# Peeling the second trip of the attention loops on three engines, and dropping two buffer-reuse waits in the feed-forward stage

A Trainium2 kernel in raw Bass, reviewed for correctness before it was run.

## The reference

~~~python
import numpy as np
import jax
import jax.numpy as jnp
def _softmax(x, axis=-1):
    return jax.nn.softmax(x, axis=axis)
def _gelu(x):
    return jax.nn.gelu(x, approximate=True)
def _silu(x):
    return jax.nn.silu(x)
def _sigmoid(x):
    return jax.nn.sigmoid(x)
def _layernorm(x, axis=-1, eps=1e-05):
    m = jnp.mean(x, axis=axis, keepdims=True)
    v = jnp.var(x, axis=axis, keepdims=True)
    return (x - m) / jnp.sqrt(v + eps)
def _scatter_add(tgt, idx, src, axis=0):
    return tgt.at[idx].add(src)
def _segment_sum(src, seg, n):
    return jax.ops.segment_sum(src, seg, n)
kernel_name = 'mk_seq_preln_d1_jaxref_r8_9670b2'
def setup_inputs(seed: int=0):
    np.random.seed(seed)
    _w = jnp.asarray
    def _L0_attn_setup():
        import jax, jax.numpy as jnp
        import numpy as np
        from math import sqrt
        EMBED_DIM = 128
        NUM_HEADS = 16
        HEAD_DIM = EMBED_DIM // NUM_HEADS
        CAUSAL = True
        key = jax.random.key(seed)
        ks = jax.random.split(key, 5)
        B, S, E = (2, 256, EMBED_DIM)
        x = jax.random.normal(ks[0], (B, S, E), dtype=jnp.float32)
        scale = 1.0 / sqrt(E)
        Wq = jax.random.normal(ks[1], (E, E), dtype=jnp.float32) * scale
        Wk = jax.random.normal(ks[2], (E, E), dtype=jnp.float32) * scale
        Wv = jax.random.normal(ks[3], (E, E), dtype=jnp.float32) * scale
        Wo = jax.random.normal(ks[4], (E, E), dtype=jnp.float32) * scale
        return {'x': x, 'Wq': Wq, 'Wk': Wk, 'Wv': Wv, 'Wo': Wo}
    _L0_attn_in = _L0_attn_setup()
    def _L0_ffn_setup():
        import jax, jax.numpy as jnp
        import numpy as np
        DIM = 128
        DEPTH = 6
        HEADS = 16
        DIM_HEAD = 64
        WINDOW = 32
        INNER = HEADS * DIM_HEAD
        DIM_INNER = int(DIM * 4 * 2 / 3)
        QK_SCALE = 8.0
        def shift_tokens(t):
            a, s = jnp.split(t, 2, -1)
            s = jnp.pad(s, ((0, 0), (1, 0), (0, 0)))[:, :-1]
            return jnp.concatenate([a, s], -1)
        def l2norm(t):
            return t / jnp.maximum(jnp.linalg.norm(t, axis=-1, keepdims=True), 1e-12)
        def rotate_half(x):
            x1, x2 = jnp.split(x, 2, -1)
            return jnp.concatenate([-x2, x1], -1)
        def rotary_tables(n):
            half = jnp.arange(0, DIM_HEAD, 2, dtype=jnp.float32)
            inv_freq = 1.0 / 10000.0 ** (half / DIM_HEAD)
            t = jnp.arange(n, dtype=jnp.float32)
            freqs = t[:, None] * inv_freq[None, :]
            freqs = jnp.concatenate([freqs, freqs], -1)
            base_scale = (half + 0.4 * DIM_HEAD) / (1.4 * DIM_HEAD)
            power = (t - n // 2) / (WINDOW // 2)
            scale = base_scale[None, :] ** power[:, None]
            scale = jnp.concatenate([scale, scale], -1)
            return (freqs, scale)
        def local_attention(q, k, v):
            b, h, n, d = q.shape
            w = WINDOW
            nw = n // w
            bq = q.reshape(b, h, nw, w, d)
            bk = k.reshape(b, h, nw, w, d)
            bv = v.reshape(b, h, nw, w, d)
            def look(t):
                p = jnp.pad(t, ((0, 0), (0, 0), (1, 0), (0, 0), (0, 0)))
                return jnp.concatenate([p[:, :, :nw], p[:, :, 1:]], axis=3)
            bk2, bv2 = (look(bk), look(bv))
            seq = jnp.arange(n).reshape(nw, w)
            seq_p = jnp.pad(seq, ((1, 0), (0, 0)), constant_values=-1)
            jt = jnp.concatenate([seq_p[:nw], seq_p[1:]], axis=1)
            it = seq[:, :, None]
            jb = jt[:, None, :]
            mask = (it < jb) | (it > jb + w) | (jb == -1)
            sim = jnp.einsum('bhwie,bhwje->bhwij', bq, bk2) * QK_SCALE
            sim = jnp.where(mask, -jnp.finfo(sim.dtype).max, sim)
            attn = jax.nn.softmax(sim, -1)
            out = jnp.einsum('bhwij,bhwje->bhwie', attn, bv2)
            return out.reshape(b, h, n, d)
        def attn_layer(x, Wqkv, qs, ksc, Wo):
            b, n, _ = x.shape
            qkv = x @ Wqkv
            q, k, v = jnp.split(qkv, 3, -1)
            sh = lambda t: t.reshape(b, n, HEADS, DIM_HEAD).transpose(0, 2, 1, 3)
            q, k, v = (sh(q), sh(k), sh(v))
            q = l2norm(q) * qs
            k = l2norm(k) * ksc
            freqs, scale = rotary_tables(n)
            cos, sin = (jnp.cos(freqs), jnp.sin(freqs))
            q = q * cos * scale + rotate_half(q) * sin * scale
            inv = 1.0 / scale
            k = k * cos * inv + rotate_half(k) * sin * inv
            out = local_attention(q, k, v)
            out = out.transpose(0, 2, 1, 3).reshape(b, n, INNER)
            return out @ Wo
        def ffn_layer(x, g, bln, W1, b1, W2, b2):
            mu = x.mean(-1, keepdims=True)
            var = ((x - mu) ** 2).mean(-1, keepdims=True)
            xn = (x - mu) / jnp.sqrt(var + 1e-05) * g + bln
            hg = xn @ W1 + b1
            a, gate = jnp.split(hg, 2, -1)
            return a * jax.nn.gelu(gate, approximate=False) @ W2 + b2
        key = jax.random.key(seed)
        ks = jax.random.split(key, 8)
        B, N = (2, 256)
        init = lambda k, shape: jax.random.normal(k, shape, jnp.float32) * 0.02
        return {'x': jax.random.normal(ks[0], (B, N, DIM), jnp.float32), 'Wqkv': init(ks[1], (DEPTH, DIM, 3 * INNER)), 'q_scale': jnp.ones((DEPTH, DIM_HEAD), jnp.float32), 'k_scale': jnp.ones((DEPTH, DIM_HEAD), jnp.float32), 'Wo': init(ks[2], (DEPTH, INNER, DIM)), 'ln_g': jnp.ones((DEPTH, DIM), jnp.float32), 'ln_b': jnp.zeros((DEPTH, DIM), jnp.float32), 'W1': init(ks[3], (DEPTH, DIM, 2 * DIM_INNER)), 'b1': jnp.zeros((DEPTH, 2 * DIM_INNER), jnp.float32), 'W2': init(ks[4], (DEPTH, DIM_INNER, DIM)), 'b2': jnp.zeros((DEPTH, DIM), jnp.float32)}
    _L0_ffn_in = _L0_ffn_setup()
    _d = {'L0_attn_x': _L0_attn_in['x'], 'L0_attn_Wq': _L0_attn_in['Wq'], 'L0_attn_Wk': _L0_attn_in['Wk'], 'L0_attn_Wv': _L0_attn_in['Wv'], 'L0_attn_Wo': _L0_attn_in['Wo'], 'L0_ffn_Wqkv': _L0_ffn_in['Wqkv'], 'L0_ffn_q_scale': _L0_ffn_in['q_scale'], 'L0_ffn_k_scale': _L0_ffn_in['k_scale'], 'L0_ffn_Wo': _L0_ffn_in['Wo'], 'L0_ffn_ln_g': _L0_ffn_in['ln_g'], 'L0_ffn_ln_b': _L0_ffn_in['ln_b'], 'L0_ffn_W1': _L0_ffn_in['W1'], 'L0_ffn_b1': _L0_ffn_in['b1'], 'L0_ffn_W2': _L0_ffn_in['W2'], 'L0_ffn_b2': _L0_ffn_in['b2']}
    _x0 = _d['L0_attn_x']
    _d['L0_attn_x'] = jax.random.normal(jax.random.fold_in(jax.random.key(seed), 1), (16, 256, 128), dtype=_x0.dtype)
    del _x0
    return _d
def reference(L0_attn_x, L0_attn_Wq, L0_attn_Wk, L0_attn_Wv, L0_attn_Wo, L0_ffn_Wqkv, L0_ffn_q_scale, L0_ffn_k_scale, L0_ffn_Wo, L0_ffn_ln_g, L0_ffn_ln_b, L0_ffn_W1, L0_ffn_b1, L0_ffn_W2, L0_ffn_b2):
    def _L0_attn_ref(x, Wq, Wk, Wv, Wo):
        import jax, jax.numpy as jnp
        import numpy as np
        from math import sqrt
        EMBED_DIM = 128
        NUM_HEADS = 16
        HEAD_DIM = EMBED_DIM // NUM_HEADS
        CAUSAL = True
        B, S, E = x.shape
        H, D = (NUM_HEADS, HEAD_DIM)
        def proj(W):
            y = jnp.einsum('bse,fe->bsf', x, W)
            return y.reshape(B, S, H, D).transpose(0, 2, 1, 3)
        q, k, v = (proj(Wq), proj(Wk), proj(Wv))
        scores = jnp.einsum('bhsd,bhtd->bhst', q, k)
        if CAUSAL:
            mask = jnp.triu(jnp.ones((S, S), dtype=bool), k=1)
            scores = jnp.where(mask, -jnp.inf, scores)
        attn = jax.nn.softmax(scores / sqrt(D), axis=-1)
        out = jnp.einsum('bhst,bhtd->bhsd', attn, v)
        out = out.transpose(0, 2, 1, 3).reshape(B, S, E)
        return jnp.einsum('bse,fe->bsf', out, Wo)
    def _L0_ffn_ref(x, Wqkv, q_scale, k_scale, Wo, ln_g, ln_b, W1, b1, W2, b2):
        import jax, jax.numpy as jnp
        import numpy as np
        DIM = 128
        DEPTH = 6
        HEADS = 16
        DIM_HEAD = 64
        WINDOW = 32
        INNER = HEADS * DIM_HEAD
        DIM_INNER = int(DIM * 4 * 2 / 3)
        QK_SCALE = 8.0
        def shift_tokens(t):
            a, s = jnp.split(t, 2, -1)
            s = jnp.pad(s, ((0, 0), (1, 0), (0, 0)))[:, :-1]
            return jnp.concatenate([a, s], -1)
        def l2norm(t):
            return t / jnp.maximum(jnp.linalg.norm(t, axis=-1, keepdims=True), 1e-12)
        def rotate_half(x):
            x1, x2 = jnp.split(x, 2, -1)
            return jnp.concatenate([-x2, x1], -1)
        def rotary_tables(n):
            half = jnp.arange(0, DIM_HEAD, 2, dtype=jnp.float32)
            inv_freq = 1.0 / 10000.0 ** (half / DIM_HEAD)
            t = jnp.arange(n, dtype=jnp.float32)
            freqs = t[:, None] * inv_freq[None, :]
            freqs = jnp.concatenate([freqs, freqs], -1)
            base_scale = (half + 0.4 * DIM_HEAD) / (1.4 * DIM_HEAD)
            power = (t - n // 2) / (WINDOW // 2)
            scale = base_scale[None, :] ** power[:, None]
            scale = jnp.concatenate([scale, scale], -1)
            return (freqs, scale)
        def local_attention(q, k, v):
            b, h, n, d = q.shape
            w = WINDOW
            nw = n // w
            bq = q.reshape(b, h, nw, w, d)
            bk = k.reshape(b, h, nw, w, d)
            bv = v.reshape(b, h, nw, w, d)
            def look(t):
                p = jnp.pad(t, ((0, 0), (0, 0), (1, 0), (0, 0), (0, 0)))
                return jnp.concatenate([p[:, :, :nw], p[:, :, 1:]], axis=3)
            bk2, bv2 = (look(bk), look(bv))
            seq = jnp.arange(n).reshape(nw, w)
            seq_p = jnp.pad(seq, ((1, 0), (0, 0)), constant_values=-1)
            jt = jnp.concatenate([seq_p[:nw], seq_p[1:]], axis=1)
            it = seq[:, :, None]
            jb = jt[:, None, :]
            mask = (it < jb) | (it > jb + w) | (jb == -1)
            sim = jnp.einsum('bhwie,bhwje->bhwij', bq, bk2) * QK_SCALE
            sim = jnp.where(mask, -jnp.finfo(sim.dtype).max, sim)
            attn = jax.nn.softmax(sim, -1)
            out = jnp.einsum('bhwij,bhwje->bhwie', attn, bv2)
            return out.reshape(b, h, n, d)
        def attn_layer(x, Wqkv, qs, ksc, Wo):
            b, n, _ = x.shape
            qkv = x @ Wqkv
            q, k, v = jnp.split(qkv, 3, -1)
            sh = lambda t: t.reshape(b, n, HEADS, DIM_HEAD).transpose(0, 2, 1, 3)
            q, k, v = (sh(q), sh(k), sh(v))
            q = l2norm(q) * qs
            k = l2norm(k) * ksc
            freqs, scale = rotary_tables(n)
            cos, sin = (jnp.cos(freqs), jnp.sin(freqs))
            q = q * cos * scale + rotate_half(q) * sin * scale
            inv = 1.0 / scale
            k = k * cos * inv + rotate_half(k) * sin * inv
            out = local_attention(q, k, v)
            out = out.transpose(0, 2, 1, 3).reshape(b, n, INNER)
            return out @ Wo
        def ffn_layer(x, g, bln, W1, b1, W2, b2):
            mu = x.mean(-1, keepdims=True)
            var = ((x - mu) ** 2).mean(-1, keepdims=True)
            xn = (x - mu) / jnp.sqrt(var + 1e-05) * g + bln
            hg = xn @ W1 + b1
            a, gate = jnp.split(hg, 2, -1)
            return a * jax.nn.gelu(gate, approximate=False) @ W2 + b2
        for i in range(DEPTH):
            x = attn_layer(shift_tokens(x), Wqkv[i], q_scale[i], k_scale[i], Wo[i]) + x
            x = ffn_layer(shift_tokens(x), ln_g[i], ln_b[i], W1[i], b1[i], W2[i], b2[i]) + x
        return x
    x = L0_attn_x
    x = x + _L0_attn_ref(_layernorm(x, axis=-1), L0_attn_Wq, L0_attn_Wk, L0_attn_Wv, L0_attn_Wo)
    x = x + _L0_ffn_ref(_layernorm(x, axis=-1), L0_ffn_Wqkv, L0_ffn_q_scale, L0_ffn_k_scale, L0_ffn_Wo, L0_ffn_ln_g, L0_ffn_ln_b, L0_ffn_W1, L0_ffn_b1, L0_ffn_W2, L0_ffn_b2)
    return x
_drawn_inputs = setup_inputs
def setup_inputs(seed=0):
    import zlib
    import numpy as np
    out = dict(_drawn_inputs(seed))
    spreads = {'L0_ffn_q_scale': (1.0, 0.6),
     'L0_ffn_k_scale': (1.0, 0.6),
     'L0_ffn_ln_g': (1.0, 0.6),
     'L0_ffn_ln_b': (0.0, 0.8),
     'L0_ffn_b1': (0.0, 0.8),
     'L0_ffn_b2': (0.0, 0.1)}
    factors = {'L0_ffn_W1': 3.694, 'L0_ffn_W2': 3.626}
    for name, (base, spread) in spreads.items():
        noise = np.random.default_rng([zlib.crc32(name.encode()), seed]).standard_normal(out[name].shape)
        drawn = base * np.exp(spread * noise) if base else spread * noise
        out[name] = jnp.asarray(drawn.astype(out[name].dtype))
    for name, factor in factors.items():
        out[name] = (out[name] * factor).astype(out[name].dtype)
    return out
~~~

## The kernel before

This version passed the check below.

Parts that the change does not touch are left out, as marked.

~~~python
from contextlib import ExitStack
import concourse.bass as bass
from concourse import mybir
F32 = mybir.dt.float32
BF16 = mybir.dt.bfloat16
ALU = mybir.AluOpType
ACT = mybir.ActivationFunctionType
AX = mybir.AxisListType
P = 128
SEQS, SEQ, DIM = 16, 256, 128
TILES = SEQ // P
HA, DA = 16, 8
DEPTH, HEADS, DH = 6, 16, 64
INNER = HEADS * DH
PAIRS = HEADS // 2
WIN = 32
NWIN = P // WIN
FF = int(DIM * 4 * 2 / 3)
FCH = [(c, min(P, FF - c)) for c in range(0, FF, P)]
NF = len(FCH)
QK_SCALE = 8.0
A_SCALE = 1.0 / float(DA) ** 0.5
EPS = 1e-5
NORM_FLOOR = 1e-12
TABLE_SET = "natural_log_exp_and_others"
# ... lines 26 to 32 left out
def build(nc, x_in, wq_t, wk_t, wv_t, wo_t, wqkv, q_scale, k_scale, wo2, ln_g, ln_b, w1, b1, w2, b2,
          c_ident, c_winmask, c_causal, c_headmask, c_rot, out):
    with ExitStack() as ctx:
        def sb(name, shape, dt=F32):
            return ctx.enter_context(nc.sbuf_tensor(name, shape, dt))
        def sem(name):
            return ctx.enter_context(nc.semaphore(name))
        ps = ctx.enter_context(nc.psum_tensor("ps", [P, 8, 512], F32))
# ... lines 41 to 60 left out
        SQ, QH = area1[:, 0, :], area1[:, 1, :]
        AQ = [area1[:, 2, :], sb("AQb", [P, 2048])[:, :]]
# ... lines 63 to 65 left out
        BQ = area2[:, 0:2048]
        V = area2[:, 2048:4096].rearrange("p (t n) -> p t n", t=TILES)
# ... lines 68 to 71 left out
        KM = area3[:, :].rearrange("p (h k) -> p h k", h=HA)
# ... lines 73 to 77 left out
        BD = sb("BD", [P, TILES, HEADS, P])
        BB = sb("BB", [P, HEADS, WIN])
# ... lines 80 to 85 left out
        G = sb("G", [P, NF, SEQ])
        H = sb("H", [P, NF, SEQ])
# ... lines 88 to 105 left out
        names = ("d_x d_wa d_c d_qkv d_qks d_wo d_ln d_ff d_out i_const i_zero i_pad i_dve i_pool "
# ... lines 107 to 109 left out
                 "s_aq s_ak s_bq s_bk s_rot s_tr s_te s_qe s_ke s_sc s_mx s_sub s_exp s_sum s_rl s_pn s_T s_bdc s_bdp "
                 "s_o s_oe s_ve s_wo s_r1 s_x2 s_x2e s_bk2 s_lnc s_lnr s_lnn s_ln s_xn s_xne s_h s_gl s_g s_y s_xc "
                 "s_tab s_fin s_exa")
        S = {n: sem(n) for n in names.split()}
        (d_x, d_wa, d_c, d_qkv, d_qks, d_wo, d_ln, d_ff, d_out, i_const, i_zero, i_pad, i_dve, i_pool,
# ... lines 115 to 118 left out
         s_bdc, s_bdp, s_o, s_oe, s_ve, s_wo, s_r1, s_x2, s_x2e, s_bk2, s_lnc, s_lnr, s_lnn, s_ln, s_xn, s_xne,
         s_h, s_gl, s_g, s_y, s_xc, s_tab, s_fin, s_exa) = [S[n] for n in names.split()]
        PJ = [ps[:, 0:2, :].rearrange("p a b -> p (a b)"), ps[:, 2:4, :].rearrange("p a b -> p (a b)")]
        SC = ps[:, 4:6, :]
        TR = [ps[:, 6, :], ps[:, 7, :]]
        N_CONST = 5
        N_WA = 7
        N_FF = 8
        block = ctx.enter_context(nc.Block())
        def stack_steps(eng, step):
            step(0, 0, True, False, False, 0)
            step(1, 1, True, True, False, 0)
            def layer_body(base, layer):
                with eng.Fori(0, SEQS - 2) as u:
                    n = eng.snap(base + u + 2)
                    step(n, u + 2, True, True, True, layer)
            with eng.Fori(0, DEPTH - 1) as L:
                layer_body(L * SEQS, L)
                step(eng.snap(L * SEQS + SEQS), 0, True, True, True, L)
# ... lines 138 to 147 left out
        def _(sp):
# ... lines 149 to 185 left out
            load_ff(0)
            with sp.Fori(0, DEPTH - 1) as L:
                sp.wait_ge(s_tab, 6 * L + 6)
                load_scales(L + 1)
# ... lines 190 to 194 left out
                load_ln(L + 1)
                sp.wait_ge(s_y, (L + 1) * SEQS)
                load_ff(L + 1)
            for q in range(4):
# ... lines 199 to 204 left out
        def _(pool):
# ... lines 206 to 220 left out
            spread_k(0)
            with pool.Fori(1, SEQS) as n:
                spread_k(pool.snap(n))
            pool.wait_ge(s_x, SEQS)
# ... lines 225 to 243 left out
            def rotate(n, t, j):
                T = 2 * n + t
# ... lines 246 to 252 left out
                pool.tensor_tensor(b4[:, :, h:DH], q4[:, :, 0:h], s4[:, :, h:DH], ALU.mult).then_inc((s_bq, s_bk)[j], 1)
                need(pool, (s_bq, s_bk)[j], 2 * T + 2)
                need(pool, (s_aq, s_ak)[j], T + 1)
                pool.tensor_tensor(AQ[t][:, col], AQ[t][:, col], BQ[:, col], ALU.add).then_inc(s_rot, 1)
            def normalise(n, t):
                T = 2 * n + t
                need(pool, s_rl, T + 1)
                p3 = Pr[:, t, :].rearrange("p (h k) -> p h k", h=HEADS)
                pool.tensor_tensor(p3, p3, lsum[:, 1, :].unsqueeze(2).broadcast_to([P, HEADS, 2 * WIN]),
                                   ALU.mult).then_inc(s_pn, 1)
            def step(n, u, head, mid, ffn, layer):
                if head:
                    if isinstance(u, int) and u == 0:
                        make_tables(0 if isinstance(n, int) else layer + 1)
                    stage_x(n, u)
                if mid:
                    normalise(n - 1, 1)
                if head:
                    rotate(n, 0, 0)
                    rotate(n, 0, 1)
                    rotate(n, 1, 0)
                    rotate(n, 1, 1)
                if mid:
                    keep_x2(n, u)
                if head:
                    normalise(n, 0)
            stack_steps(pool, step)
        @block.scalar
        def _(act):
            act.preload_act_table_set(TABLE_SET)
            def rsqrt_guess(n, ready, lsem, done):
                need(act, ready, 3 * n + 3)
                act.activation(lw[:, 1, :], lw[:, 0, :], ACT.Ln).then_inc(lsem, 1)
                need(act, lsem, 2 * n + 1)
                act.activation(lw[:, 2, :], lw[:, 1, :], ACT.Exp, scale=-0.5).then_inc(lsem, 1)
            def a_head(n):
                rsqrt_guess(n, a_lnc, a_lnr, a_lnr)
                need(act, a_xt, n + 1)
                need(act, a_v, n)
                act.activation(xhT[:, :], TR[0][:, 0:SEQ], ACT.Copy).then_inc(a_xe, 1)
                need(act, a_qk, n + 1)
                need(act, a_s, 4 * n)
                act.activation(AqT[:, :], TR[1][:, 0:SEQ], ACT.Copy).then_inc(a_qe, 1)
                need(act, a_km, n)
                act.activation(AkT[:, :], TR[1][:, SEQ:2 * SEQ], ACT.Copy).then_inc(a_ke, 1)
            def a_values(n):
                need(act, a_v, n + 1)
                need(act, a_pv, n)
                act.activation(Vp[:, :, :, 0:DA],
                               TR[0][:, 0:SEQ].rearrange("p (t h d) -> p t h d", t=TILES, d=DA), ACT.Copy).then_inc(a_ve, 1)
            def a_exp(n, g):
                if g == 0:
                    need(act, a_t, 12 * n)
                need(act, a_nm, 4 * n + g + 1)
                bank = 3 * (g % 2)
                for h in range(4 * g, 4 * g + 4):
                    k = h - 4 * g
                    act.activation(E0[:, h, :], ps[:, bank, k * P:(k + 1) * P], ACT.Exp,
                                   bias=nmx[:, 1, 0, h:h + 1], scale=A_SCALE)
                    last = act.activation(E1[:, h, :], ps[:, bank + 1 + k // 2, (k % 2) * SEQ:(k % 2 + 1) * SEQ], ACT.Exp,
                                          bias=nmx[:, 1, 1, h:h + 1], scale=A_SCALE)
                last.then_inc(a_e, 1)
            def x1_norm(n):
                rsqrt_guess(n, b_lnc, b_lnr, b_lnr)
            def a_step(n, head, mid):
                if mid:
                    for g in range(4):
                        a_exp(n - 1, g)
                if head:
                    a_head(n)
                if head:
                    a_values(n)
                if mid:
                    x1_norm(n - 1)
            act.wait_ge(i_zero, 2)
            a_step(0, True, False)
            with act.Fori(1, SEQS) as n:
                a_step(act.snap(n), True, True)
            a_step(SEQS, False, True)
            act.wait_ge(s_x, SEQS)
            act.wait_ge(i_zero, 6)
            def evac_shifted(dst, sem, n, tr):
                h = DIM // 2
                act.activation(dst[0:h, 0:SEQ], tr[0:h, 0:SEQ], ACT.Copy)
                act.activation(dst[h:DIM, 1:SEQ + 1], tr[h:DIM, 0:SEQ], ACT.Copy).then_inc(sem, 1)
            def x_evac(n):
                need(act, s_xt, n + 1)
                need(act, s_pv, 2 * n)
                evac_shifted(xsT, s_xe, n, TR[0])
            def exps(n, t):
                T = 2 * n + t
                need(act, s_sub, T + 1)
                act.activation(Pr[:, t, :], Pr[:, t, :], ACT.Exp).then_inc(s_exp, 1)
            def gelus(n):
                for c, (_, m) in enumerate(FCH):
                    need(act, s_h, 3 * n + c + 1)
                    if c == 0:
                        need(act, s_g, 3 * n)
                    act.activation(G[0:m, c, :], TR[(c + 1) % 2][0:m, SEQ:2 * SEQ], ACT.Gelu,
                                   bias=b1s[0:m, 1, c:c + 1]).then_inc(s_gl, 1)
            def squares(n, t):
                T = 2 * n + t
                need(act, s_pq, T + 1)
                need(act, s_rq, T)
                act.activation(SQ[:, 0:INNER], PJ[t * 0][:, :], ACT.Square).then_inc(s_sqq, 1)
                need(act, s_pk, T + 1)
                need(act, s_rk, T)
                act.activation(SQ[:, INNER:2 * INNER], PJ[1][:, :], ACT.Square).then_inc(s_sqk, 1)
            def norm_guess(n, t):
                T = 2 * n + t
                need(act, s_fl, T + 1)
                act.activation(ss[:, 2, :], ss[:, 1, :], ACT.Ln).then_inc(s_lg, 1)
                need(act, s_lg, T + 1)
                act.activation(ss[:, 3, :], ss[:, 2, :], ACT.Exp, scale=-0.5).then_inc(s_iv, 1)
            def v_evac(n, t):
                T = 2 * n + t
                need(act, s_pv, T + 1)
                need(act, s_o, 2 * 2 * n)
                act.activation(V[:, t, :], PJ[t][:, :], ACT.Copy).then_inc(s_ve, 1)
            def qk_evac(n, t):
                T = 2 * n + t
                for g in range(4):
                    tr = TR[(g + t) % 2][:, :].rearrange("p (c n) -> p c n", c=4)
                    need(act, s_tr, 4 * T + g + 1)
                    need(act, s_sc, T)
                    c = slice(4 * (g % 2), 4 * (g % 2) + 4)
                    if g < 2:
                        act.activation(qT[:, c, :], tr, ACT.Copy).then_inc(s_te, 1)
                    else:
                        at = slice(WIN + P * t, WIN + P * t + P)
                        act.activation(kbd[0:DH, c, 0, at], tr[0:DH], ACT.Copy)
                        act.activation(kbd[DH:P, c, 1, at], tr[DH:P], ACT.Copy).then_inc(s_te, 1)
            def band_prev(n, t):
                T = 2 * n + t
                need(act, s_T, T + 1)
                need(act, s_o, 2 * T if t == 1 else 2 * T - 2)
                for w in range(NWIN):
                    src = PTr[32 * w:32 * w + 32, :, 0, :]
                    if w:
                        last = act.activation(BD[32 * w - 32:32 * w, t, :, 32 * w:32 * w + 32], src, ACT.Copy)
                    elif t:
                        act.activation(BB[P - WIN:P, :, :], src, ACT.Copy)
                last.then_inc(s_bdp, 1)
            def o_evac(n, t):
                T = 2 * n + t
                for g in range(2):
                    need(act, s_o, 2 * T + g + 1)
                    need(act, s_wo, n)
                    act.activation(oT[:, t, 4 * g:4 * g + 4, :], TR[(g + t) % 2][:, :].rearrange("p (c n) -> p c n", c=4),
                                   ACT.Copy).then_inc(s_oe, 1)
            def x2_evac(n):
                need(act, s_x2, n + 1)
                need(act, s_bk2, n)
                evac_shifted(x2T, s_x2e, n, TR[0])
            def xn_evac(n, layer_wait):
                need(act, s_xn, n + 1)
                need(act, s_h, 3 * n)
                act.wait_ge(d_ln, layer_wait)
                act.activation(xnT[:, :], TR[0][:, 0:SEQ], ACT.Identity, bias=lnb[:, :], scale=lng[:, :]).then_inc(s_xne, 1)
            def step(n, u, head, mid, ffn, layer):
                first = isinstance(u, int) and not isinstance(n, int)
                if head:
                    x_evac(n)
                if mid:
                    exps(n - 1, 1)
                if ffn:
                    act.wait_ge(d_ff, 16 * N_FF * (layer + 1))
                    gelus(n - 2)
                if head:
                    squares(n, 0)
                if ffn:
                    act.preload_act_table_set(TABLE_SET)
                if head:
                    norm_guess(n, 0)
# ... lines 427 to 452 left out
        def _(dve):
# ... lines 454 to 470 left out
                dve.tensor_tensor(y1, y0, t1, ALU.mult).then_inc(chain, 1)
                dve.wait_ge(chain, 4 * n + 4)
            def normalised(n, dst, src, rsem, nsem, done):
                need(dve, rsem, 2 * n + 2)
                newton(n, TILES, lw[:, 0, :], lw[:, 2, :], lw[:, 3, :], lw[:, 4, :], nsem)
                for t in range(TILES):
                    last = dve.tensor_scalar(dst[:, t, :], src[:, t, :], mv[:, t, 0:1], lw[:, 4, t:t + 1],
                                             ALU.subtract, ALU.mult)
                last.then_inc(done, 1)
            dve.wait_ge(d_c, 16 * N_CONST)
            dve.tensor_copy(ident_h[:, :], ident[:, :]).then_inc(i_const, 1)
            dve.tensor_copy(causal[:, :], causal_f[:, :]).then_inc(i_const, 1)
            dve.tensor_copy(wmask[:, :, :], wmask_f[:, :, :]).then_inc(i_const, 1)
            dve.wait_ge(d_x, 16)
            def a_norm(n):
                un = slice(0, TILES) if isinstance(n, int) else bass.ds(n * TILES, TILES)
                xt = xres[:, un, :]
                moments(n, a_lnc, xt)
                need(dve, a_xt, n)
                normalised(n, xh, xt, a_lnr, a_lnn, a_xh)
            def a_max(n, g):
                bank = 3 * (g % 2)
                need(dve, a_s, 4 * n + g + 1)
                if g == 0:
                    need(dve, a_e, 4 * n)
                hs = slice(4 * g, 4 * g + 4)
                dve.tensor_reduce(nmx[:, 0, 0, hs], ps[:, bank, :].rearrange("p (h k) -> p h k", h=4), AX.X, ALU.max)
                dve.tensor_reduce(nmx[:, 0, 1, hs], ps[:, bank + 1:bank + 3, :].rearrange("p a (h k) -> p (a h) k", h=2),
                                  AX.X, ALU.max).then_inc(a_mx, 1)
                need(dve, a_mx, 4 * n + g + 1)
                dve.tensor_scalar(nmx[:, 1, :, hs], nmx[:, 0, :, hs], -A_SCALE, None, ALU.mult).then_inc(a_nm, 1)
            def a_evac(n, g):
                if g == 0:
                    need(dve, a_pv, n)
                for j in range(3):
                    i = 3 * g + j
                    slot = (i + (0 if i < 6 else 0)) % 2
                    need(dve, a_t, 12 * n + i + 1)
                    src = TR[slot][:, :].rearrange("p (h q) -> p h q", h=4)
                    dst = (PT0[:, 4 * g:4 * g + 4, 0:P], PT0[:, 4 * g:4 * g + 4, P:SEQ], PT1[:, 4 * g:4 * g + 4, :])[j]
                    dve.tensor_copy(dst, src).then_inc(a_te, 1)
            def a_divide(n):
                need(dve, a_pv, n + 1)
                dve.transpose(AoT[:, :], ps[:, 0:2, :].rearrange("p a q -> p (a q)")).then_inc(a_oe, 1)
                need(dve, a_oe, n + 1)
                o3 = AoT[:, :].rearrange("p (b r) -> p b r", r=32)
                dve.reciprocal(Arl[:, :], o3[:, :, DA]).then_inc(a_rc, 1)
                need(dve, a_rc, n + 1)
                dve.tensor_tensor(o3, o3, Arl[:, :].unsqueeze(2).broadcast_to([P, 32, 32]), ALU.mult).then_inc(a_mu, 1)
                need(dve, a_mu, n + 1)
                need(dve, a_wo, n)
                dve.transpose(AoN[:, :, :].rearrange("p c q -> p (c q)"), AoT[:, :]).then_inc(a_on, 1)
            def a_residual(n):
                un = bass.ds(n * TILES, TILES) if not isinstance(n, int) else slice(n * TILES, n * TILES + TILES)
                need(dve, a_wo, n + 1)
                dve.tensor_tensor(x1[:, un, :], ps[:, 5, 0:SEQ].rearrange("p (t e) -> p t e", t=TILES), xres[:, un, :],
                                  ALU.add).then_inc(a_x1, 1)
                need_apart(dve, i_dve, a_x1, n + 1)
                moments(n, b_lnc, x1[:, un, :])
                normalised(n, xres[:, un, :], x1[:, un, :], b_lnr, b_lnn, s_x)
            def a_step(n, head, mid):
                if mid:
                    a_max(n - 1, 0)
                    a_max(n - 1, 1)
                    a_evac(n - 1, 0)
                    a_max(n - 1, 2)
                    a_evac(n - 1, 1)
                    a_max(n - 1, 3)
                if head:
                    a_norm(n)
                if mid:
                    a_evac(n - 1, 2)
                    a_evac(n - 1, 3)
                    a_divide(n - 1)
                    a_residual(n - 1)
            a_step(0, True, False)
            with dve.Fori(1, SEQS) as n:
                a_step(dve.snap(n), True, True)
            a_step(SEQS, False, True)
            def soft_max(n, t):
                T = 2 * n + t
                s3 = SC.rearrange("p a (h k) -> p (a h) k", k=2 * WIN)
                need(dve, s_sc, T + 1)
                dve.tensor_reduce(mx[:, :], s3, AX.X, ALU.max).then_inc(s_mx, 1)
                need(dve, s_mx, T + 1)
                dve.tensor_tensor(Pr[:, t, :].rearrange("p (h k) -> p h k", h=HEADS), s3,
                                  mx[:, :].unsqueeze(2).broadcast_to([P, HEADS, 2 * WIN]), ALU.subtract).then_inc(s_sub, 1)
            def soft_sum(n, t):
                T = 2 * n + t
                need(dve, s_exp, T + 1)
                dve.tensor_reduce(lsum[:, 0, :], Pr[:, t, :].rearrange("p (h k) -> p h k", h=HEADS), AX.X, ALU.add).then_inc(s_sum, 1)
                need(dve, s_sum, T + 1)
                need(dve, s_pn, T)
                dve.reciprocal(lsum[:, 1, :], lsum[:, 0, :]).then_inc(s_rl, 1)
            def turn(n, t):
                T = 2 * n + t
                need(dve, s_pn, T + 1)
                need(dve, s_bdp, T)
                dve.transpose(PTr[:, :, :, :].rearrange("p h b i -> p (h b i)"), Pr[:, t, :]).then_inc(s_T, 1)
                need(dve, s_T, T + 1)
                need(dve, s_o, 2 * T - 2)
                for w in range(NWIN):
                    rows = slice(32 * w, 32 * w + 32)
                    last = dve.tensor_copy(BD[rows, t, :, rows], PTr[rows, :, 1, :])
                last.then_inc(s_bdc, 1)
            def gated(n):
                for c, (_, m) in enumerate(FCH):
                    need(dve, s_gl, 3 * n + c + 1)
                    if c == 0:
                        need(dve, s_y, n)
                    dve.scalar_tensor_tensor(H[0:m, c, :], TR[(c + 1) % 2][0:m, 0:SEQ], b1s[0:m, 0, c:c + 1],
                                             G[0:m, c, :], ALU.add, ALU.mult).then_inc(s_g, 1)
            def sums(n, t):
                T = 2 * n + t
                need(dve, s_sqq, T + 1)
                dve.tensor_reduce(ss[:, 0, 0:HEADS], SQ[:, 0:INNER].rearrange("p (h d) -> p h d", d=DH), AX.X, ALU.add).then_inc(s_rq, 1)
                need(dve, s_sqk, T + 1)
                dve.tensor_reduce(ss[:, 0, HEADS:], SQ[:, INNER:].rearrange("p (h d) -> p h d", d=DH), AX.X, ALU.add).then_inc(s_rk, 1)
                need(dve, s_rk, T + 1)
                dve.tensor_scalar(ss[:, 1, :], ss[:, 0, :], NORM_FLOOR * NORM_FLOOR, None, ALU.max).then_inc(s_fl, 1)
            def scaled(n, t):
                T = 2 * n + t
                need(dve, s_iv, T + 1)
                newton(T, 2 * HEADS, ss[:, 1, :], ss[:, 3, :], ss[:, 4, :], inv[:, :], s_nw)
                for j in range(2):
                    col = slice(j * INNER, (j + 1) * INNER)
                    need(dve, (s_bq, s_bk)[j], 2 * T)
                    dve.tensor_tensor(QH[:, col].rearrange("p (h d) -> p h d", d=DH),
                                      PJ[j][:, :].rearrange("p (h d) -> p h d", d=DH),
                                      inv[:, j * HEADS:(j + 1) * HEADS].unsqueeze(2).broadcast_to([P, HEADS, DH]),
                                      ALU.mult).then_inc((s_qh, s_kh)[j], 1)
                for j in range(2):
                    col = slice(j * INNER, (j + 1) * INNER)
                    need(dve, (s_qh, s_kh)[j], T + 1)
                    need(dve, s_tr, 4 * T - 6 + 2 * j)
                    dve.tensor_tensor(AQ[t][:, col].rearrange("p (h d) -> p h d", d=DH),
                                      QH[:, col].rearrange("p (h d) -> p h d", d=DH),
                                      tab[:, t, 2 * j, :].unsqueeze(1).broadcast_to([P, HEADS, DH]),
                                      ALU.mult).then_inc((s_aq, s_ak)[j], 1)
            def residual2(n, u):
                need(dve, s_y, n + 1)
                need(dve, s_xc, n + 1)
                xr = xres[:, unit(u, 2), :]
                dve.tensor_tensor(xr, TR[0][:, 0:SEQ].rearrange("p (t e) -> p t e", t=TILES), xr, ALU.add).then_inc(s_x, 1)
            def residual1(n, u):
                need(dve, s_wo, n + 1)
                need(dve, s_xc, n)
                dve.tensor_tensor(x2s[:, :, :], TR[1][:, 0:SEQ].rearrange("p (t e) -> p t e", t=TILES),
                                  xres[:, unit(u, 1), :], ALU.add).then_inc(s_r1, 1)
            def layer_norm(n):
                src = TR[1][:, 0:SEQ].rearrange("p (t e) -> p t e", t=TILES)
                need_apart(dve, i_dve, s_bk2, n + 1)
                moments(n, s_lnc, src)
                need(dve, s_xn, n)
                normalised(n, xn, src, s_lnr, s_lnn, s_ln)
            def step(n, u, head, mid, ffn, layer):
                if mid:
                    soft_max(n - 1, 1)
                if ffn:
                    gated(n - 2)
                if mid:
                    soft_sum(n - 1, 1)
                if head:
                    sums(n, 0)
                if ffn:
                    residual2(n - 2, u)
                if head:
                    if isinstance(u, int) and u == 0:
                        dve.wait_ge(s_tab, 6 if isinstance(n, int) else 6 * layer + 12)
                    scaled(n, 0)
                if mid:
                    turn(n - 1, 1)
                if head:
                    sums(n, 1)
                    scaled(n, 1)
                if mid:
                    residual1(n - 1, u)
                if head:
                    soft_max(n, 0)
                    soft_sum(n, 0)
                if mid:
                    layer_norm(n - 1)
                if head:
                    turn(n, 0)
            stack_steps(dve, step)
            dve.wait_ge(s_x, (DEPTH + 1) * SEQS)
# ... lines 657 to 660 left out
        def _(pe):
# ... lines 662 to 704 left out
                    if i < 2:
                        need(pe, a_ve, n + 1)
                    elif i in (6, 7):
                        need(pe, a_te, 12 * n + i)
                        if i == 7:
                            need(pe, a_ke, n + 2)
                        else:
                            need(pe, a_xe, n + 2)
                    else:
                        need(pe, a_te, 12 * n + i - 1)
                    for k in range(4):
                        h = 4 * g + k
                        src = (E0[:, h, :], E1[:, h, 0:P], E1[:, h, P:SEQ])[j]
                        last = tp(TR[i % 2][:, k * P:(k + 1) * P], src, ident[:, :])
                    last.then_inc(a_t, 1)
            def a_values(n):
                need(pe, a_te, 12 * n + 12)
                for c in range(4):
                    for g in range(4):
                        h = 4 * c + g
                        o = ps[32 * g:32 * g + 32, c // 2, (c % 2) * SEQ:(c % 2 + 1) * SEQ]
                        mm(o, Vp[:, 0, h, :], PT0[:, h, :], start=(c % 2 == 0), stop=False, skip_group_check=True)
                for c in range(4):
                    for g in range(4):
                        h = 4 * c + g
                        o = ps[32 * g:32 * g + 32, c // 2, (c % 2) * SEQ + P:(c % 2 + 1) * SEQ]
                        last = mm(o, Vp[:, 1, h, :], PT1[:, h, :], start=False, stop=True, skip_group_check=True)
                last.then_inc(a_pv, 1)
            def a_output(n):
                need(pe, a_on, n + 1)
                for t in range(TILES):
                    for c in range(4):
                        last = mm(ps[:, 5, t * P:(t + 1) * P], AoN[:, c, t * P:(t + 1) * P], Wap[:, c, :],
                                  start=(c == 0), stop=(c == 3))
                last.then_inc(a_wo, 1)
            def a_step(n, head, mid):
                if mid:
                    a_scores(n - 1, 0)
                    a_scores(n - 1, 1)
                    a_transposes(n - 1, 0)
                    a_scores(n - 1, 2)
                    a_transposes(n - 1, 1)
                    a_scores(n - 1, 3)
                if head:
                    if mid:
                        need(pe, a_te, 12 * n - 12 + 6)
                    a_turn(n)
                    a_project(n)
                if mid:
                    if not head:
                        a_tail_transposes(n - 1)
                    else:
                        a_transposes(n - 1, 2)
                        a_transposes(n - 1, 3)
                    a_values(n - 1)
                if head:
                    if mid:
                        need(pe, a_te, 12 * n)
                    a_project_v(n)
                if mid:
                    a_output(n - 1)
            def a_tail_transposes(n):
                for g in (2, 3):
                    need(pe, a_e, 4 * n + g + 1)
                    for j in range(3):
                        i = 3 * g + j
                        need(pe, a_te, 12 * n + i - 1)
                        for k in range(4):
                            h = 4 * g + k
                            src = (E0[:, h, :], E1[:, h, 0:P], E1[:, h, P:SEQ])[j]
                            last = tp(TR[i % 2][:, k * P:(k + 1) * P], src, ident[:, :])
                        last.then_inc(a_t, 1)
            pe.wait_ge(d_c, 16 * N_CONST)
            pe.wait_ge(i_const, 3)
            pe.wait_ge(d_wa, 16 * N_WA)
            a_step(0, True, False)
            with pe.Fori(1, SEQS) as n:
                a_step(pe.snap(n), True, True)
            a_step(SEQS, False, True)
            pe.wait_ge(s_x, SEQS)
            def turn_x(n):
                need(pe, s_st, n + 1)
                need(pe, s_xne, n - 1)
                for t in range(TILES):
                    last = tp(TR[0][:, t * P:(t + 1) * P], xst[:, t, :], ident[:, :])
                last.then_inc(s_xt, 1)
            def hidden(n):
                need(pe, s_xne, n + 1)
                for c, (f0, m) in enumerate(FCH):
                    if c == 0:
                        need(pe, s_ln, n + 1)
                    if c == 1:
                        need(pe, s_xe, n + 3) if not tail else None
                    if c == 2:
                        need(pe, s_g, 3 * n + 1)
                    for half in range(2):
                        last = mm(TR[(c + 1) % 2][0:m, half * SEQ:(half + 1) * SEQ],
                                  W1[:, half * FF + f0:half * FF + f0 + m], xnT[:, :], start=True, stop=True)
                    last.then_inc(s_h, 1)
            def project(n, t):
                T = 2 * n + t
                need(pe, s_xe, n + 1)
                xt = xsT[:, t * P:(t + 1) * P]
                if t == 0:
                    need(pe, s_ve, T - 1)
                else:
                    need(pe, s_qh, T)
                for b in range(2):
                    last = mm(PJ[0][:, b * 512:(b + 1) * 512], xt, Wqkv[:, b * 512:(b + 1) * 512], start=True, stop=True)
                last.then_inc(s_pq, 1)
                if t == 0:
                    need(pe, s_ve, T)
                else:
                    need(pe, s_kh, T)
                for b in range(2):
                    last = mm(PJ[1][:, b * 512:(b + 1) * 512], xt, Wqkv[:, INNER + b * 512:INNER + (b + 1) * 512],
                              start=True, stop=True)
                last.then_inc(s_pk, 1)
            def project_v(n, t):
                need(pe, (s_qh, s_kh)[t], 2 * n + 2)
                xt = xsT[:, t * P:(t + 1) * P]
                for b in range(2):
                    last = mm(PJ[t][:, b * 512:(b + 1) * 512], xt, Wqkv[:, 2 * INNER + b * 512:2 * INNER + (b + 1) * 512],
                              start=True, stop=True)
                last.then_inc(s_pv, 1)
            def values(n, t, ffn):
                T = 2 * n + t
                need(pe, s_bdc, T + 1)
                need(pe, s_bdp, T + 1)
                need(pe, s_ve, T + 1)
                for g in range(2):
                    slot = TR[(g + t) % 2]
                    if t == 0:
                        if ffn:
                            need(pe, s_g, 3 * (n - 1) + 2 + g)
                    elif g == 0:
                        need(pe, s_oe, 2 * T)
                    elif ffn:
                        need(pe, s_x, SEQS + n)
                    else:
                        need(pe, s_oe, 2 * T)
                    for c in range(4):
                        for k in range(2):
                            h = 2 * (4 * g + c) + k
                            last = mm(slot[DH * k:DH * k + DH, c * P:(c + 1) * P], V[:, t, h * DH:(h + 1) * DH], BD[:, t, h, :],
                               start=(c == 0), stop=False, skip_group_check=True)
                    for c in range(4):
                        for k in range(2):
                            h = 2 * (4 * g + c) + k
                            if t:
                                last = mm(slot[DH * k:DH * k + DH, c * P:c * P + WIN],
                                          V[P - WIN:P, 0, h * DH:(h + 1) * DH], BB[P - WIN:P, h, :],
                                          start=False, stop=True, skip_group_check=True)
# ... lines 858 to 865 left out
            def turn_qk(n, t, mid):
                T = 2 * n + t
# ... lines 868 to 884 left out
            def scores(n, t):
                T = 2 * n + t
# ... lines 887 to 915 left out
            def feed_out(n, mid):
                need(pe, s_g, 3 * n + 3)
                if mid:
                    need(pe, s_oe, 4 * (n + 1) + 1)
                for t in range(TILES):
                    for c, (_, m) in enumerate(FCH):
                        k = m + (c == NF - 1)
                        last = mm(TR[0][:, t * P:(t + 1) * P], H[0:k, c, t * P:(t + 1) * P], W2[0:k, c, :],
                                  start=(c == 0), stop=(c == NF - 1))
                last.then_inc(s_y, 1)
            tail = False
            def step(n, u, head, mid, ffn, layer):
# ... lines 928 to 967 left out
def constants():
    import numpy as np
    f = np.float32
    low = f(-3.0e38)
# ... lines 972 to 994 left out
def kernel(**inputs):
    import numpy as _np
    import concourse.bacc as _bacc
    from concourse.bass_utils import run_bass_kernel_spmd as _run
    nc = _bacc.Bacc("TRN2", target_bir_lowering=False, num_devices=1)
    arrays, args = {}, []
    def give(name, a):
        a = _np.ascontiguousarray(a)
        arrays[name] = a
        args.append(nc.dram_tensor(name, a.shape, mybir.dt.from_np(a.dtype), kind="ExternalInput").ap())
# ... lines 1005 to 1011 left out
    args.append(nc.dram_tensor("out_0", (SEQS, SEQ, DIM), F32, kind="ExternalOutput").ap())
# ... lines 1013 to 1016 left out
~~~

## The change

The attention phase software-pipelines sixteen sequences. This version takes the first steady-state step (n = 1) out of the hardware loop on the scalar, vector and tensor engines, so that it is emitted with constant wait values and constant addresses, and starts each `Fori` at 2. In the stack phase it drops two waits, `s_g` before the GELU writes G and `s_y` before the gated product writes H, because waits already present on other engines or earlier in the same queue imply them. The result should be the same arithmetic with less sequencer work.

~~~diff
--- before.py
+++ after.py
@@ -325,9 +325,10 @@
                 if mid:
                     x1_norm(n - 1)
             act.wait_ge(i_zero, 2)
             a_step(0, True, False)
-            with act.Fori(1, SEQS) as n:
+            a_step(1, True, True)
+            with act.Fori(2, SEQS) as n:
                 a_step(act.snap(n), True, True)
             a_step(SEQS, False, True)
             act.wait_ge(s_x, SEQS)
             act.wait_ge(i_zero, 6)
@@ -345,10 +346,8 @@
                 act.activation(Pr[:, t, :], Pr[:, t, :], ACT.Exp).then_inc(s_exp, 1)
             def gelus(n):
                 for c, (_, m) in enumerate(FCH):
                     need(act, s_h, 3 * n + c + 1)
-                    if c == 0:
-                        need(act, s_g, 3 * n)
                     act.activation(G[0:m, c, :], TR[(c + 1) % 2][0:m, SEQ:2 * SEQ], ACT.Gelu,
                                    bias=b1s[0:m, 1, c:c + 1]).then_inc(s_gl, 1)
             def squares(n, t):
                 T = 2 * n + t
@@ -543,9 +542,10 @@
                     a_evac(n - 1, 3)
                     a_divide(n - 1)
                     a_residual(n - 1)
             a_step(0, True, False)
-            with dve.Fori(1, SEQS) as n:
+            a_step(1, True, True)
+            with dve.Fori(2, SEQS) as n:
                 a_step(dve.snap(n), True, True)
             a_step(SEQS, False, True)
             def soft_max(n, t):
                 T = 2 * n + t
@@ -575,10 +575,8 @@
                 last.then_inc(s_bdc, 1)
             def gated(n):
                 for c, (_, m) in enumerate(FCH):
                     need(dve, s_gl, 3 * n + c + 1)
-                    if c == 0:
-                        need(dve, s_y, n)
                     dve.scalar_tensor_tensor(H[0:m, c, :], TR[(c + 1) % 2][0:m, 0:SEQ], b1s[0:m, 0, c:c + 1],
                                              G[0:m, c, :], ALU.add, ALU.mult).then_inc(s_g, 1)
             def sums(n, t):
                 T = 2 * n + t
@@ -777,9 +775,10 @@
             pe.wait_ge(d_c, 16 * N_CONST)
             pe.wait_ge(i_const, 3)
             pe.wait_ge(d_wa, 16 * N_WA)
             a_step(0, True, False)
-            with pe.Fori(1, SEQS) as n:
+            a_step(1, True, True)
+            with pe.Fori(2, SEQS) as n:
                 a_step(pe.snap(n), True, True)
             a_step(SEQS, False, True)
             pe.wait_ge(s_x, SEQS)
             def turn_x(n):
~~~

## The check

The check is the build for the chip, then a run in the instruction-level simulator with its race detector on. The run must end, and the outputs must be finite and agree with the reference within bounds. The ways it can end:

A. it passes
B. a data race: two accesses to the same memory (SBUF, PSUM or DRAM) that nothing orders, a PSUM bank conflict among them
C. a semaphore race: a wait that different increments can meet, or an increment or clear that is not ordered with a wait and can change what the wait sees
D. deadlock or hang: instructions wait on each other for ever, whether the build finds the cycle, the simulator stops, or the run times out
E. NaN or inf turns up in an output or on the way
F. wrong values: finite, but they differ from the reference by more than the check allows
G. a read of memory that was never written or still holds another tile's data, or an access out of bounds
H. the build refuses the kernel: no space, an operand or instruction that the hardware rules do not allow, or a check of the builder such as low-precision accumulation
I. the chip stops the program with an error

## The review, before the run

**Dropped wait on G (`need(act, s_g, 3 * n)`).** `gelus(n)` writes G, which `gated(n-1)` reads on the vector engine.
- `gelus(n)` still waits for `s_h` at 3n+1, which `hidden(n)` raises after `need(pe, s_ln, n + 1)`.
- `layer_norm(n)` raises that `s_ln` in vector step n+1. In that step `gated((n+1)-2) = gated(n-1)` comes earlier in the queue.
- The chain gated(n-1) → layer_norm(n) → hidden(n) → gelus(n) therefore orders the reuse, in the drain steps too. Closed.

**Dropped wait on H (`need(dve, s_y, n)`).** `gated(n)` writes H, which `feed_out(n-1)` reads on the tensor engine.
- `residual2(n-1)` runs in vector step n+1 and contains `need(dve, s_y, n)`.
- `gated(n)` runs in step n+2 of the same queue, so it repeats a wait already passed. Closed.

**PSUM banks TR[0] and TR[1].** `hidden` still holds chunk 2 behind `s_g` 3n+1, and `gated` chunk c still follows `s_gl` 3n+c+1. The scalar and vector reads of one bank stay ordered.

**Semaphore counts.** Each engine still runs steps 0, 1, 2..15 and 16, so every semaphore gets the same total. Pool keeps `Fori(1, SEQS)`; its `spread_k` still covers n = 0 to 15. No semaphore gains a second incrementing engine. Constant wait values of zero or below already occur in step 0, for example `need(act, a_v, n)`, so the `need` helper copes with them.

**Constant n in the peeled step.** Some functions choose addresses by the type of n, and step 1 now passes a Python integer where a loop value came before.
- `a_residual(n)` takes `slice(n * TILES, n * TILES + TILES)` for an integer. With n-1 = 0 that is 0:2, which is right.
- `a_norm(n)` does not do the same. It reads `un = slice(0, TILES) if isinstance(n, int) else bass.ds(n * TILES, TILES)`. The integer branch was written for n = 0 and ignores n.
- Before the change the only integer head step was `a_step(0, True, False)`; the drain step has `head` False. Now `a_step(1, True, True)` calls `a_norm(1)` with an integer. It gets `xres[:, 0:2, :]` where sequence 1 lives in `xres[:, 2:4, :]`.

**What the machine then does.** At that moment `xres[:, 0:2, :]` still holds the raw input of sequence 0. `a_residual(0)` overwrites it only later in the same step. So `xh` for n = 1 is the layer norm of sequence 0, and q, k, v and the attention output are those of sequence 0 again. `a_residual(1)`, in the first loop trip, adds that to the correct `xres[:, 2:4, :]`. Sequence 1 becomes x[1] + attn(ln(x[0])), and the whole stack runs on it. Sequences 0 and 2..15 are right.

**Size of the error.** The projections have scale 1/sqrt(128) on unit-variance rows. Row 0 attends only to itself, so its attention output has a spread near 1. Exchanging it for an independent sequence shifts row 0 by about 1.4. Late rows average over many keys and shift by roughly 0.1 or more. One sequence of sixteen is wrong throughout, well past rounding.

**Could something else be reported first?** The wrong slice was loaded under `dve.wait_ge(d_x, 16)`, so it is initialised. Its later overwrite is on the same engine, and follows `a_wo`, which the tensor engine raises after its projections of `xh`. No race, no uninitialised read and no bounds error arises. All values are finite, and no wait count depends on the slice, so the run ends.

**Least trusted place:** the integer branch of `un` in `a_norm`, reached from the peeled vector-engine step.

Chances: A 3%, B 2%, C 1%, D 1%, E 0.5%, F 91%, G 0.5%, H 0.5%, I 0.5%.

Forecast: F.

## The result

The version gave wrong values.

~~~text
output 0 (16, 256, 128): relative error 9.795e-02 (under 2e-2 is asked for); farthest at (1, 3, 58): 4.930575370788574 for -12.263340950012207
~~~

## The repair

A later version passed the same check. Against the failing version:

~~~diff
--- before.py
+++ after.py
@@ -476,19 +476,19 @@
                     last = dve.tensor_scalar(dst[:, t, :], src[:, t, :], mv[:, t, 0:1], lw[:, 4, t:t + 1],
                                              ALU.subtract, ALU.mult)
                 last.then_inc(done, 1)
             dve.wait_ge(d_c, 16 * N_CONST)
             dve.tensor_copy(ident_h[:, :], ident[:, :]).then_inc(i_const, 1)
             dve.tensor_copy(causal[:, :], causal_f[:, :]).then_inc(i_const, 1)
             dve.tensor_copy(wmask[:, :, :], wmask_f[:, :, :]).then_inc(i_const, 1)
             dve.wait_ge(d_x, 16)
             def a_norm(n):
-                un = slice(0, TILES) if isinstance(n, int) else bass.ds(n * TILES, TILES)
+                un = slice(n * TILES, n * TILES + TILES) if isinstance(n, int) else bass.ds(n * TILES, TILES)
                 xt = xres[:, un, :]
                 moments(n, a_lnc, xt)
                 need(dve, a_xt, n)
                 normalised(n, xh, xt, a_lnr, a_lnn, a_xh)
             def a_max(n, g):
                 bank = 3 * (g % 2)
                 need(dve, a_s, 4 * n + g + 1)
                 if g == 0:
                     need(dve, a_e, 4 * n)
~~~

## Why

**The lines.** The vector engine's attention loop used to run trips 1 to 15 inside `with dve.Fori(1, SEQS) as n:`, where `a_step` received `dve.snap(n)`. The change emits `a_step(1, True, True)` ahead of a loop that starts at 2, so `a_norm` is called with the Python integer 1. It chooses its slice by type:

`un = slice(0, TILES) if isinstance(n, int) else bass.ds(n * TILES, TILES)`

With TILES = 256 / 128 = 2, the integer branch gives tiles 0 and 1 for every integer. That was right while the only integer head step was `a_step(0, True, False)`. For n = 1 the tiles should be 2 and 3.

**The order of events on the vector engine.**
- In the peeled step, `a_norm(1)` stands before `a_residual(0)`. It reads `xres[:, 0:2, :]`, which still holds the raw input of sequence 0.
- `moments` and `normalised` therefore put the layer norm of sequence 0 into `xh` a second time. The tensor engine projects it, and the attention of step 1 is that of sequence 0.
- In the same step `a_residual(0)` uses 0:2, which is right for sequence 0.
- In the first remaining loop trip, n = 2, `a_step` calls `a_residual(1)` with a loop value. It adds the repeated attention output to the correct `xres[:, 2:4, :]`.
- After the attention phase sequence 1 is thus x[1] + attention(layernorm(x[0])). All six layers run on the layer norm of it.

**The message.** The farthest element is at (1, 3, 58): sequence 1, the one the arithmetic names. Every value is finite, no semaphore target depends on the slice, and the wrong slice was loaded behind `dve.wait_ge(d_x, 16)`. So the run ends and only the comparison objects, with 9.795e-02 against a bound of 2e-2.

**The repair.** It changes one line: the integer branch becomes `slice(n * TILES, n * TILES + TILES)`. For n = 0 this is the old slice, and for n = 1 it is 2:4. It is a cure, since both branches now name the same tiles for the same n.

**What had nothing to do with it.** The peeled steps on the scalar and tensor engines remain in the version that passed, as does the removal of `need(act, s_g, 3 * n)` and `need(dve, s_y, n)`. The peeled step on the vector engine remains too: it is what passed the integer 1 to `a_norm`, and it does no harm here once the slice is right. The run after the repair shows that none of these makes this check fail by itself.

**What the evidence does not settle.** The tool prints one position and one total, so it does not show that the other fifteen sequences were right; that follows from the code. How the relative error is formed is not printed. If it is a ratio of root-sum-squares over sequences of similar size, 0.098 overall means about 0.098 × 4 = 0.39 within sequence 1. That figure was not run.

## On a chip

Yes, the fault would do the same harm on a chip: the slice is fixed when the kernel is built, so the vector engine would normalise tiles 0 and 1 in place of 2 and 3 and end without an error. This rests on the code; no chip run is shown.

## The review in hindsight

The review was right, in both letter and cause. The deciding step was to ask which functions choose an address by the type of n once step 1 passes a plain integer. It then set `a_residual`, whose integer branch uses n, beside `a_norm`, whose integer branch does not. Placing `a_norm(1)` before `a_residual(0)` in `a_step` gave the contents of the wrong slice, and the earlier `dve.wait_ge(d_x, 16)` ruled out an uninitialised read. The named sequence matches the tool's position.

It also closed both removed waits by chains through other lines (`s_ln` by way of `hidden`, and the earlier `need(dve, s_y, n)` in `residual2`). The repaired version passed without those waits, which agrees.

One weakness is small: the size of the error was estimated only at the attention output, and the gain through the six layers was not worked out. The element that came out farthest differs by about 17, much more than the 1.4 estimated there. The conclusion did not depend on it.

## What to carry to other kernels

When a trip is peeled out of a hardware loop, look for every `isinstance(n, int)` and every address in the step's callees, and evaluate the constant branch at the new constant. A branch written for n = 0 may drop n altogether. Such a fault can leave semaphore counts, initialisation and ordering intact, as here, where of the check's tests only the comparison with the reference objected. Where the output is indexed by trip, as here, the index of the farthest error can point to the trip to look at.
